# A change to a kernel

A Trainium2 kernel in raw Bass for eight cores. Each change is traced through the code before it is run; then its result is given, and at the end why.

## The inputs

From the reference program:

~~~python
kernel_name = 'mk_prb_d1_jaxref_1024_64761f'
def setup_inputs(seed: int = 0):
    np.random.seed(seed)
    _w = jnp.asarray
    def _L0_attn_setup():
        import jax, jax.numpy as jnp
        import numpy as np
        key = jax.random.key(seed)
        ks = jax.random.split(key, 5)
        B, T, D = (4, 4096, 1024)
        x = jax.random.normal(ks[0], (B, T, D), dtype=jnp.float32)
        Wqkv = jax.random.normal(ks[1], (D, 3 * D), dtype=jnp.float32) * D ** (-0.5)
        bqkv = jax.random.normal(ks[2], (3 * D,), dtype=jnp.float32) * 0.02
        Wout = jax.random.normal(ks[3], (D, D), dtype=jnp.float32) * D ** (-0.5)
        bout = jax.random.normal(ks[4], (D,), dtype=jnp.float32) * 0.02
        return {'x': x, 'Wqkv': Wqkv, 'bqkv': bqkv, 'Wout': Wout, 'bout': bout}
    _L0_attn_in = _L0_attn_setup()
    def _L0_ffn_setup():
        import jax, jax.numpy as jnp
        import numpy as np
        D_IN, D_HID = (1024, 4096)
        def _ternary(key, shape):
            return jax.random.randint(key, shape, -1, 2).astype(jnp.float32)
        def _tlin(x, w, s):
            return jnp.einsum('bsi,oi->bso', x, w) * s
        key = jax.random.key(seed)
        ks = jax.random.split(key, 12)
        inv = lambda fan: 1.0 / np.sqrt(fan).astype(np.float32)
        return {'x': jax.random.normal(ks[0], (4, 2048, D_IN), dtype=jnp.float32), 'w1_w': _ternary(ks[1], (D_HID, D_IN)), 'w1_s': jax.random.uniform(ks[2], (D_HID,), dtype=jnp.float32) * inv(D_IN), 'w2_w': _ternary(ks[3], (D_HID, D_IN)), 'w2_s': jax.random.uniform(ks[4], (D_HID,), dtype=jnp.float32) * inv(D_IN), 'h1_w': _ternary(ks[5], (D_HID, D_HID)), 'h1_s': jax.random.uniform(ks[6], (D_HID,), dtype=jnp.float32) * inv(D_HID), 'h2_w': _ternary(ks[7], (D_HID, D_HID)), 'h2_s': jax.random.uniform(ks[8], (D_HID,), dtype=jnp.float32) * inv(D_HID), 'w3_w': _ternary(ks[9], (D_IN, D_HID)), 'w3_s': jax.random.uniform(ks[10], (D_IN,), dtype=jnp.float32) * inv(D_HID)}
    _L0_ffn_in = _L0_ffn_setup()
    _d = {
        "L0_attn_x": _L0_attn_in["x"],
        "L0_attn_Wqkv": _L0_attn_in["Wqkv"],
        "L0_attn_bqkv": _L0_attn_in["bqkv"],
        "L0_attn_Wout": _L0_attn_in["Wout"],
        "L0_attn_bout": _L0_attn_in["bout"],
        "L0_ffn_w1_w": _L0_ffn_in["w1_w"],
        "L0_ffn_w1_s": _L0_ffn_in["w1_s"],
        "L0_ffn_w2_w": _L0_ffn_in["w2_w"],
        "L0_ffn_w2_s": _L0_ffn_in["w2_s"],
        "L0_ffn_h1_w": _L0_ffn_in["h1_w"],
        "L0_ffn_h1_s": _L0_ffn_in["h1_s"],
        "L0_ffn_h2_w": _L0_ffn_in["h2_w"],
        "L0_ffn_h2_s": _L0_ffn_in["h2_s"],
        "L0_ffn_w3_w": _L0_ffn_in["w3_w"],
        "L0_ffn_w3_s": _L0_ffn_in["w3_s"],
    }
    _x0 = _d["L0_attn_x"]
    _d["L0_attn_x"] = jax.random.normal(jax.random.fold_in(jax.random.key(seed), 1), (4, 4096, 1024), dtype=_x0.dtype)
    del _x0
    return _d
~~~

## The kernel

This version passes the check below. Parts that the changes do not touch are left out, as marked.

~~~python
import numpy as np
import ml_dtypes
import concourse.bass as bass
import concourse.mybir as mybir
from concourse.bass_utils import run_bass_kernel_spmd
from contextlib import ExitStack
F32 = mybir.dt.float32
BF16 = mybir.dt.bfloat16
F16 = mybir.dt.float16
AF = mybir.ActivationFunctionType
ALU = mybir.AluOpType
B, T, D, H = 4, 4096, 1024, 4096
NCORES = 8
TT = 1024
DC = D // 128
HC = H // 128
EPS = 1e-5
f32 = np.float32
TILES = [2, 3, 0, 1]
PIECES = [(0, 0, 512), (0, 512, 512), (1, 0, 1024), (2, 0, 1024), (3, 0, 1024)]
QP = (3, 4)
NORMS = [("k", 0), ("k", 1), ("k", 2), ("k", 3), ("q", 3), ("k", 4), ("q", 4)]
LAYER_GROUPS = [16, 16, 4]
LAYER_BASE = [0, 16, 32]
NG = 36
OPERAND = [
# ... lines 27 to 30 left out
RESULT = [{11: 7, 12: 8, 21: 9, 22: 10}, {11: 2, 12: 5, 21: 4, 22: 6}]
WO_FROM = 8
NR = 9
class Ring:
    def __init__(self):
        self.items = []
        self.at = {}
    def add(self, key):
        self.at[key] = len(self.items)
        self.items.append(key)
# ... lines 41 to 43 left out
        for kind in ("k", "q", "v"):
# ... lines 45 to 57 left out
def psum_order():
    place, before, last = {}, {}, {}
    def use(key, *banks):
        place[key] = banks
        before[key] = []
        for b in banks:
            if last.get(b) is not None and last[b] not in before[key]:
                before[key].append(last[b])
            last[b] = key
    def pair(n):
        return 2 * n, 2 * n + 1
    def stats(p):
        half = (p,) if p < 2 else (0, 1)
        use(("sum", p, 0), *[2 + h for h in half])
        use(("ssq", p, 0), *[4 + h for h in half])
    stats(0)
    for p, (_, lo, n) in enumerate(PIECES):
        half = (p,) if p < 2 else (0, 1)
        for oc in range(DC):
            if p < 2:
                use(("k", p, oc), (6, 7, 0, 1)[oc % 4])
            else:
                use(("k", p, oc), *pair((3, 0)[oc % 2]))
            if p < 4 and oc == (3 if p == 0 else 1):
                stats(p + 1)
        use(("kn", p, 0), *[4 + h for h in half])
        for oc in range(DC):
            if p in QP:
                use(("q", p, oc), *pair((3, 0, 1)[oc % 3]))
        if p in QP:
            use(("qn", p, 0), 2, 3)
        for oc in range(DC):
            if p < 2:
                use(("v", p, oc), (6, 7, 0, 1)[oc % 4])
            else:
                use(("v", p, oc), *pair((3, 0, 2 if p in QP else 1)[oc % 3]))
    for t in range(2):
        for n in range(HC):
            use(("w1", t, n), *pair((1, 2, 3, 0)[(2 * n) % 4]))
            use(("w2", t, n), *pair((1, 2, 3, 0)[(2 * n + 1) % 4]))
            if t == 0 and n % 2 and n // 2 >= WO_FROM:
                m = n - 1 - 2 * WO_FROM
                use(("wo", 0, m), *pair((1, 2, 3, 0)[m % 4]))
                use(("wo", 0, m + 1), *pair((1, 2, 3, 0)[(m + 1) % 4]))
        use(("st", t, 0), 0, 1)
        use(("st", t, 1), 2, 3)
    return place, before
def build_program():
    nc = bass.Bass("TRN2", target_bir_lowering=False, dynamic_dma_scratch_size=4096)
    x_hbm = nc.dram_tensor("x_fm", [D, T], F32, kind="ExternalInput").ap()
    wqkv = nc.dram_tensor("wqkv_t", [12, 128, 2048], F32, kind="ExternalInput").ap()
    wout = nc.dram_tensor("wout_t", [4, 128, 2048], F32, kind="ExternalInput").ap()
    w1 = nc.dram_tensor("w1_t", [16, 128, 2048], F32, kind="ExternalInput").ap()
    w2 = nc.dram_tensor("w2_t", [16, 128, 2048], F32, kind="ExternalInput").ap()
    h1 = nc.dram_tensor("h1_t", [64, 128, 2048], F32, kind="ExternalInput").ap()
    h2 = nc.dram_tensor("h2_t", [64, 128, 2048], F32, kind="ExternalInput").ap()
    w3 = nc.dram_tensor("w3_t", [16, 128, 2048], F32, kind="ExternalInput").ap()
    consts = nc.dram_tensor("consts", [128, 168], F32, kind="ExternalInput").ap()
    ones_h = nc.dram_tensor("ones_bf", [128, 128], BF16, kind="ExternalInput").ap()
    out_h = nc.dram_tensor("out_fm", [D, T // 2], F32, kind="ExternalOutput").ap()
    part_h = nc.dram_tensor("part_fm", [D, T // 2], F32).ap()
    xn1_h = nc.dram_tensor("xn1", [128, DC * TT], F16).ap()
    RING = ring_order()
    PLACE, BEFORE = psum_order()
    with ExitStack() as ctx:
        en = ctx.enter_context
        cst = en(nc.sbuf_tensor("cst", [128, 168], F32))
        ones_sb = en(nc.sbuf_tensor("ones_sb", [128, 128], BF16))
        kv_acc = en(nc.sbuf_tensor("kv_acc", [128, 8], F32))
        kvp = en(nc.sbuf_tensor("kvp", [128, 8], F32))
        blk = en(nc.sbuf_tensor("blk", [128, 11 * 8192], F16))
        ring = en(nc.sbuf_tensor("ring", [128, NR * 2048], F16))
        ta = en(nc.sbuf_tensor("ta", [128, 512], F32))
        tb = en(nc.sbuf_tensor("tb", [128, 512], F32))
        tu = en(nc.sbuf_tensor("tu", [128, 512], F32))
        ps = en(nc.psum_tensor("ps", [128, 4096], F32))
        BK, BV, BO, S1C, S2C, H1C, H2C, S3C = 8, 16, 24, 32, 64, 96, 128, 160
        def block(b, lo=0, n=8192):
            return blk[:, b * 8192 + lo:b * 8192 + lo + n]
        def chunk(b, c, n=1):
            return block(b, c * 512, n * 512)
        def f32_at(b, lo, n):
            return block(b, lo // 2, 2 * n).bitcast(F32)
        xs = [blk[:, j * 2048:(j + 1) * 2048].bitcast(F32) for j in range(10)]
        xb = [block(2, 4096 + j * 1024, 1024).bitcast(BF16) for j in range(2)]
# ... lines 143 to 155 left out
        xn_buf = [block(9), block(10)]
# ... lines 157 to 160 left out
        quads = blk[:, :].rearrange("p (b c t) -> p b c t", b=11, c=16)
        def rows(buf, c, n=TT):
            return buf[:, c * n:(c + 1) * n]
        def slot(pos, n=2048):
            return ring[:, (pos % NR) * 2048:(pos % NR) * 2048 + n]
        def area(key):
            banks = PLACE[key]
            return ps[:, banks[0] * 512:(banks[-1] + 1) * 512]
        def halves(key):
            return [ps[:, b * 512:(b + 1) * 512] for b in PLACE[key]]
        def seg(ap, p):
            _, lo, n = PIECES[p]
            return ap[:, lo:lo + n]
        def steps(ap, p):
            _, lo, n = PIECES[p]
            return [ap[:, c:c + 512] for c in range(lo, lo + n, 512)]
        def bank(k, G):
            n = {1: 0, 2: 0, 6: 1, 7: 1, 4: 1}.get(k, 2 + G % 2)
            return ps[:, n * 512:(n + 1) * 512]
        def sem(name):
            return en(nc.semaphore(name))
        s_ini, s_one = sem("s_ini"), sem("s_one")
        s_x = [sem(f"s_x{j}") for j in range(14)]
        s_w = [sem(f"s_w{j}") for j in range(NR)]
        s_xo = [sem(f"s_xo{j}") for j in range(4)]
        s_po = [sem(f"s_po{j}") for j in range(4)]
        s_save = sem("s_save")
        s_load = sem("s_load")
        s_pt = [sem(f"s_pt{j}") for j in range(8)]
        s_ot = [sem(f"s_ot{j}") for j in range(8)]
        s_sum, s_ssq, s_nrm, s_wo = sem("s_sum"), sem("s_ssq"), sem("s_nrm"), sem("s_wo")
        s_mm = {kind: sem("s_mm_" + kind) for kind in ("k", "q", "v", "w1", "w2")}
        s_P = {k: sem(f"s_P{k}") for k in range(1, 8)}
        s_take = {kind: sem("s_take_" + kind) for kind in ("k", "q", "v")}
        s_sqx, s_sqk = sem("s_sqx"), sem("s_sqk")
        s_u2, s_ln, s_rstd = sem("s_u2"), sem("s_ln"), sem("s_rstd")
        s_kln, s_rk, s_qln, s_rq = sem("s_kln"), sem("s_rk"), sem("s_qln"), sem("s_rq")
        s_sil, s_a = sem("s_sil"), sem("s_a")
        s_g = {q: sem(f"s_g{q}") for q in (11, 12, 21, 22)}
        s_set, s_xb, s_mean, s_var, s_ub = sem("s_set"), sem("s_xb"), sem("s_mean"), sem("s_var"), sem("s_ub")
        s_sqp, s_kp = sem("s_sqp"), sem("s_kp")
        s_na, s_xn, s_tp, s_tm, s_kv = sem("s_na"), sem("s_xn"), sem("s_tp"), sem("s_tm"), sem("s_kv")
        s_qs, s_qk, s_A, s_add = sem("s_qs"), sem("s_qk"), sem("s_A"), sem("s_add")
        s_S = {n: sem(f"s_S{n}") for n in range(1, 5)}
        s_T = {n: sem(f"s_T{n}") for n in range(1, 5)}
        s_b, s_u3, s_c22, s_c21, s_c12 = sem("s_b"), sem("s_u3"), sem("s_c22"), sem("s_c21"), sem("s_c12")
        s_y = {q: sem(f"s_y{q}") for q in (11, 12, 21, 22)}
        X_FILL = {}
        count = [0] * 10
        for p in range(5):
            for c in range(DC):
                if p < 2:
                    X_FILL[(p, c)] = (c - c % 2 if p else 10 + c // 2), 16
                    count[c] = 16 * (c % 2 == 0)
                else:
# ... lines 216 to 218 left out
        def x_slot(p, c):
            return xs[(PIECES[p][0] * DC + c) % 10]
        def x_landed(eng, p, c):
            j, value = X_FILL[(p, c)]
            eng.wait_ge(s_x[j], value)
            return seg(x_slot(p, c), p)
        def group_of(t, layer, j):
            return t * NG + LAYER_BASE[layer] + j
        def where(G):
            t, g = divmod(G, NG)
            layer = 0 if g < 16 else 1 if g < 32 else 2
            return t, layer, g - LAYER_BASE[layer]
        def result_count(G):
            t, layer, j = where(G)
            return t * 32 + LAYER_BASE[layer] + j + 1
        def y_count(G):
            t, layer, j = where(G)
            return t * 4 + j + 1
        def t_count(t, layer, q):
            return t * 12 + layer * 4 + q + 1
# ... lines 239 to 272 left out
        for pos, (kind, _, _) in enumerate(RING.items):
# ... lines 274 to 276 left out
        def landed(eng, key):
            pos = RING.at[key]
            eng.wait_ge(s_w[pos % NR], fills[pos])
            return slot(pos)
        def weight_source(kind, i, n):
            if kind in ("k", "q", "v"):
                return wqkv[{"q": 0, "k": 4, "v": 8}[kind] + n, :, :]
            if kind in ("w1", "w2", "wo"):
                return {"w1": w1, "w2": w2, "wo": wout}[kind][n, :, :]
            quarter = ("A11", "A21", "A22", "A12").index(kind)
            layer, j = where(n)[1:]
            return (h1, h2, w3)[layer][j * 4 + quarter, :, :]
        def pool_program(po):
            for pos, (kind, i, n) in enumerate(RING.items):
                if kind == "S1":
                    continue
                if pos == 0:
                    po.wait_ge(s_x[11], 16)
                if pos == 2:
                    po.wait_ge(s_x[4], 16)
                if pos >= NR:
                    po.wait_ge(*ring_done(pos - NR))
                    if RING.items[pos - NR][0] == "S1":
                        po.wait_ge(s_S[2], ring_done(pos - NR)[1])
                po.dma_start(out=slot(pos), in_=weight_source(kind, i, n)).then_inc(s_w[pos % NR], 16)
        def out_rows(j, q):
            return j + (4 if q in (21, 22) else 0)
        Y = [(t, j, q) for t in range(2) for j in range(4) for q in (11, 22, 21, 12)]
        Y_AT = {key: n for n, key in enumerate(Y)}
        def y_place(t, j, q):
            r, col = out_rows(j, q), t * TT + (512 if q in (12, 22) else 0)
            return slice(r * 128, (r + 1) * 128), slice(col, col + 512)
        def sp_program(sp):
            sp.dma_start(out=ones_sb[:, :], in_=ones_h).then_inc(s_one, 16)
            for p in range(2):
                if p == 1:
                    sp.dma_start(out=cst[:, :], in_=consts).then_inc(s_ini, 16)
                    sp.wait_ge(s_x[12], 16)
                t0 = TILES[0] * TT + p * 512
                for c in range(0, DC, 2):
                    sp.dma_start(out=blk[:, c * 2048:(c + 2) * 2048].bitcast(F32).rearrange("p (c t) -> p c t", c=2)
                                 [:, :, p * 512:(p + 1) * 512],
                                 in_=x_hbm[c * 128:(c + 2) * 128, t0:t0 + 512].rearrange("(c p) t -> p c t", c=2)
                                 ).then_inc(s_x[X_FILL[(p, c)][0]], 16)
            for p in range(2, 5):
                i = PIECES[p][0]
                for c in range(DC):
                    n = i * DC + c
                    if n >= 10:
                        sp.wait_ge(s_xn, n - 9 + DC)
                    sp.dma_start(out=xs[n % 10], in_=x_hbm[c * 128:(c + 1) * 128, TILES[i] * TT:(TILES[i] + 1) * TT]
                                 ).then_inc(s_x[n % 10], 16)
            sp.wait_ge(s_xn, 5 * DC)
            sp.dma_start(out=xn1_h, in_=xn_buf[1]).then_inc(s_save, 16)
            sp.wait_ge(s_save, 16)
            sp.wait_ge(s_mm["v"], 5 * DC)
            def load_x(n):
                t, c = divmod(n, DC)
                if n >= 4:
                    sp.wait_ge(s_po[n % 4], 16 * (n // 4))
                sp.dma_start(out=xo[n % 4], in_=x_hbm[c * 128:(c + 1) * 128, t * TT:(t + 1) * TT]
                             ).then_inc(s_xo[n % 4], 16)
            for n in range(3):
                load_x(n)
            for n in range(2 * DC):
                t, c = divmod(n, DC)
                sp.wait_ge(s_add, n + 1)
                sp.dma_start(out=part_h[c * 128:(c + 1) * 128, t * TT:(t + 1) * TT], in_=xo[n % 4]
                             ).then_inc(s_po[n % 4], 16)
                if n + 3 < 2 * DC:
                    load_x(n + 3)
            for j in range(4):
                sp.wait_ge(s_po[j], 64)
            def load_part(n):
                t, j, q = Y[n]
                r, col = y_place(t, j, q)
                sp.dma_start(out=pt[n % 8], in_=part_h[r, col]).then_inc(s_pt[n % 8], 16)
            for t in range(2):
                sp.wait_ge(s_P[7], group_of(t, 1, 15) + 1)
                if t == 0:
                    sp.wait_ge(s_P[2], group_of(0, 1, 15) + 1)
                    sp.dma_start(out=xn_buf[0], in_=xn1_h).then_inc(s_load, 16)
                for n in range(16 * t, 16 * t + 8):
                    load_part(n)
                for n in range(16 * t, 16 * t + 16):
                    _, j, q = Y[n]
                    r, col = y_place(t, j, q)
                    sp.wait_ge(s_y[q], t * 4 + j + 1)
                    sp.dma_start(out=out_h[r, col], in_=ot[n % 8]).then_inc(s_ot[n % 8], 16)
                    if n + 8 < 16 * t + 16:
                        load_part(n + 8)
            for j in range(8):
                sp.wait_ge(s_ot[j], 64)
        def pe_program(pe):
            def room(key):
                for old in BEFORE[key]:
                    if old[0] == "st":
                        products_taken(old)
                    else:
                        pe.wait_ge(*taken(old))
            def products_taken(key):
                last = group_of(key[1], 2, 3)
                if key[2] == 0:
                    pe.wait_ge(s_y[11], y_count(last))
                    pe.wait_ge(s_c21, last + 1)
                else:
                    pe.wait_ge(s_c12, last + 1)
            def stat_pair(p, j):
                J = p * 4 + j
                if j == 0:
                    room(("sum", p, 0))
                    room(("ssq", p, 0))
                pe.wait_ge(s_xb, J + 1)
                for out, src in zip(halves(("sum", p, 0)), steps(xb[J % 2], p)):
                    m = pe.matmul(out, ones_sb[:, :], src, start=(j == 0), stop=(j == 3))
                m.then_inc(s_sum, 1)
                pe.wait_ge(s_sqp, J + 1)
                for out, src in zip(halves(("ssq", p, 0)), steps(sq[J % 2], p)):
                    m = pe.matmul(out, ones_sb[:, :], src, start=(j == 0), stop=(j == 3))
                m.then_inc(s_ssq, 1)
            def norm_pair(kind, p, j):
                key = (kind + "n", p, 0)
                if j == 0:
                    room(key)
                J = NORMS.index((kind, p)) * 4 + j
                pe.wait_ge(s_kp, J + 1)
                for out, src in zip(halves(key), steps(kp[j], p)):
                    m = pe.matmul(out, ones_sb[:, :], src, start=(j == 0), stop=(j == 3))
                m.then_inc(s_nrm, 1)
            def out_tile(kind, p, oc):
                i = PIECES[p][0]
                w = landed(pe, (kind, i, oc // 2))
                room((kind, p, oc))
                for kc in range(DC):
                    if oc == 0 and kind == "k":
                        pe.wait_ge(s_xn, p * DC + kc + 1)
                    lo = kc * 256 + oc % 2 * 128
                    for out, src in zip(halves((kind, p, oc)), steps(rows(xn_buf[i % 2], kc), p)):
                        m = pe.matmul(out, w[:, lo:lo + 128], src, start=(kc == 0), stop=(kc == DC - 1))
                m.then_inc(s_mm[kind], 1)
            def first_tiles():
                for oc in range(4):
                    room(("k", 0, oc))
                w = [landed(pe, ("k", 0, oc // 2)) for oc in range(4)]
                for kc in range(DC):
                    if kc in (3, 5, 7):
                        stat_pair(1, kc // 2 - 1)
                    pe.wait_ge(s_xn, kc + 1)
                    for oc in range(4):
                        lo = kc * 256 + oc % 2 * 128
                        m = pe.matmul(halves(("k", 0, oc))[0], w[oc][:, lo:lo + 128],
                                      steps(rows(xn_buf[0], kc), 0)[0], start=(kc == 0), stop=(kc == DC - 1))
                        if kc == DC - 1:
                            m.then_inc(s_mm["k"], 1)
            def hidden1(t):
                xn = xn_buf[0]
                if t == 1:
                    pe.wait_ge(s_load, 16)
                for u in range(16):
                    a = landed(pe, ("w1", t, u))
                    b = landed(pe, ("w2", t, u))
                    for jo in range(2):
                        n = 2 * u + jo
                        for kind, w in (("w1", a), ("w2", b)):
                            p = halves((kind, t, n))
                            room((kind, t, n))
                            for kc in range(DC):
                                for h in range(2):
                                    m = pe.matmul(p[h], w[:, kc * 256 + jo * 128:kc * 256 + (jo + 1) * 128],
                                                  rows(xn, kc)[:, h * 512:(h + 1) * 512],
                                                  start=(kc == 0), stop=(kc == DC - 1))
                            m.then_inc(s_mm[kind], 1)
                    if t == 0 and u >= WO_FROM:
                        attention_out(*divmod(u - WO_FROM, 4))
            def attention_out(s, u):
                w = landed(pe, ("wo", s, u))
                for jo in range(2):
# ... lines 454 to 456 left out
                    for kc in range(DC):
                        if u == 0 and jo == 0:
                            pe.wait_ge(s_qk, s * DC + kc + 1)
                        for h in range(2):
                            m = pe.matmul(p[h], w[:, kc * 256 + jo * 128:kc * 256 + (jo + 1) * 128],
# ... lines 462 to 464 left out
            def product(k, G, w, first):
                t, layer, j = where(G)
                for kc in range(16):
                    if j == 0 and k in (1, 2, 3):
                        quad = {1: 11, 2: 21, 3: 22}[k]
                        if layer > 0:
                            pe.wait_ge(s_g[quad], t * 32 + LAYER_BASE[layer - 1] + kc + 1)
                        else:
                            pe.wait_ge(s_A, t * HC + 2 * kc + (1 if k == 1 else 2))
                    if j == 0 and k >= 4 and kc % 4 == 0:
                        pe.wait_ge(s_T[{4: 4, 5: 1, 6: 2, 7: 3}[k]], t_count(t, layer, kc // 4))
                    m = pe.matmul(bank(k, G), w[:, kc * 128:(kc + 1) * 128], chunk(OPERAND[layer][k], kc),
                                  start=(first and kc == 0), stop=(kc == 15),
                                  skip_group_check=not first)
                m.then_inc(s_P[k], 1)
            def finish(G):
                t, _, g = G // NG, 0, G % NG
                pe.wait_ge(s_u3, G + 1)
                product(4, G, slot(RING.at[("A22", t, g)]), False)
                pe.wait_ge(s_c22, G + 1)
                pe.wait_ge(s_S[4], G + 1)
                product(3, G, slot(RING.at[("A12", t, g)]), False)
# ... lines 487 to 510 left out
                product(2, G, landed(pe, ("A12", t, g)), False)
                pe.wait_ge(s_b, G + 1)
                pe.wait_ge(s_S[3], G + 1)
                product(7, G, slot(RING.at[("A21", t, g)]), False)
                if g == NG - 1:
                    finish(G)
            pe.wait_ge(s_one, 16)
            for j in range(4):
                stat_pair(0, j)
            first_tiles()
            stat_pair(1, 3)
            for oc in range(4, DC):
                out_tile("k", 0, oc)
            for oc in range(DC):
                out_tile("v", 0, oc)
                if oc >= 4:
                    norm_pair("k", 0, oc - 4)
            for p in range(1, 5):
                for oc in range(DC):
                    out_tile("k", p, oc)
                    if p < 4 and oc % 2:
                        stat_pair(p + 1, oc // 2)
                normed = "k"
                if p in QP:
                    for oc in range(DC):
                        out_tile("q", p, oc)
                        if oc < 4:
                            norm_pair("k", p, oc)
                    normed = "q"
                for oc in range(DC):
                    out_tile("v", p, oc)
                    if oc < 4:
                        norm_pair(normed, p, oc)
            for t in range(2):
                hidden1(t)
                for g in range(NG):
                    group(t * NG + g)
        def act_program(ac):
            def square_x(p, c):
                J = p * 4 + c // 2
                src = x_landed(ac, p, c)
                if c % 2 == 0 and J >= 2:
                    ac.wait_ge(s_ssq, J - 1)
                out = sq_odd[J % 2] if c % 2 else sq[J % 2]
                ac.activation(seg(out, p), src, AF.Square).then_inc(s_sqx, 1)
            def rstd(p):
                mean, r, u = seg(tmp_f, p), seg(rstd_b, p), seg(u_b, p)
                ac.wait_ge(s_mean, p + 1)
                ac.activation(u, mean, AF.Square).then_inc(s_u2, 1)
                ac.wait_ge(s_var, p + 1)
                ac.activation(r, r, AF.Ln, bias=f32(EPS)).then_inc(s_ln, 1)
                ac.wait_ge(s_ln, p + 1)
                ac.activation(r, r, AF.Exp, scale=f32(-0.5)).then_inc(s_rstd, 1)
            def take(kind, p, oc):
                i = PIECES[p][0]
                dst, bias0, value = {"k": (kbuf, BK, p * DC + oc + 1), "v": (vbuf, BV, p * DC + oc + 1),
                                     "q": (qbuf[i - 2], 0, (p - 3) * DC + oc + 1)}[kind]
                dst = seg(rows(dst, oc), p)
                if kind != "q" and i > 0:
                    ac.wait_ge(s_tp, (i - 1) * DC + oc + 1)
                ac.wait_ge(s_mm[kind], value)
                ac.activation(dst, area((kind, p, oc)), AF.Identity,
                              bias=cst[:, bias0 + oc:bias0 + oc + 1]).then_inc(s_take[kind], 1)
                if kind == "v":
                    return
                n, j = NORMS.index((kind, p)), oc // 2
                if oc % 2 == 0 and n > 0:
                    ac.wait_ge(s_nrm, n * 4 + j - 3)
                if oc % 2 and n * 4 + j > 0:
                    ac.wait_ge(s_kp, n * 4 + j)
                ac.wait_ge(s_take[kind], value)
                ac.activation(seg(kp_odd if oc % 2 else kp[j], p), dst, AF.Square).then_inc(s_sqk, 1)
            def inverse_norm(kind, p):
                dst, s_mid, s_out, value = {"k": (rstdn_b, s_kln, s_rk, p + 1),
                                            "q": (rq_b, s_qln, s_rq, p - 2)}[kind]
                dst = seg(dst, p)
                if kind == "k" and p > 1:
                    ac.wait_ge(s_kv, PIECES[p][0] * DC)
                if kind == "q" and p > 3:
                    ac.wait_ge(s_qs, DC)
                ac.wait_ge(s_nrm, NORMS.index((kind, p)) * 4 + 4)
                ac.activation(dst, area((kind + "n", p, 0)), AF.Ln).then_inc(s_mid, 1)
                ac.wait_ge(s_mid, value)
                ac.activation(dst, dst, AF.Exp, scale=f32(-0.5)).then_inc(s_out, 1)
            def gate(t):
                if t == 1:
                    ac.wait_ge(s_y[21], 4)
                    ac.wait_ge(s_y[12], 4)
                for n in range(HC):
                    v = t * HC + n
                    ac.wait_ge(s_mm["w1"], v + 1)
                    if n > 1:
                        ac.wait_ge(s_A, v - 1)
                    ac.activation(sil[n % 2], area(("w1", t, n)), AF.Silu,
                                  scale=cst[:, S1C + n:S1C + n + 1]).then_inc(s_sil, 1)
# ... lines 606 to 617 left out
            def rest(G):
                results(G, 22, tu[:, :], (s_c22, G + 1))
                results(G, 21, ta[:, :], (s_c21, G + 1))
            def group(G):
# ... lines 622 to 626 left out
                if g > 0:
                    if where(G - 1)[1] < 2:
                        ac.wait_ge(s_g[21], result_count(G - 1))
                    else:
                        ac.wait_ge(s_y[21], y_count(G - 1))
                else:
                    ac.wait_ge(s_A, (t + 1) * HC)
                ac.activation(ta[:, :], bank(1, G), AF.Identity).then_inc(s_a, 1)
                if g > 0:
                    results(G - 1, 12, tb[:, :], (s_c12, G))
                results(G, 11, bank(1, G), (s_P[2], G + 1))
            for c in range(DC):
                square_x(0, c)
            rstd(0)
            for c in range(DC):
                square_x(1, c)
            ac.wait_ge(s_ini, 16)
            for oc in range(DC):
                if oc == 3:
                    rstd(1)
                take("k", 0, oc)
            for oc in range(DC):
                take("v", 0, oc)
            inverse_norm("k", 0)
            for p in range(1, 5):
                for oc in range(DC):
                    take("k", p, oc)
                    if p < 4:
                        square_x(p + 1, oc)
                if p < 4:
                    rstd(p + 1)
                normed = "k"
                if p in QP:
                    for oc in range(DC):
                        take("q", p, oc)
                        if oc == 4:
                            inverse_norm("k", p)
                    normed = "q"
                for oc in range(DC):
                    take("v", p, oc)
                    if oc == 4:
                        inverse_norm(normed, p)
            for t in range(2):
                gate(t)
                for g in range(NG):
                    group(t * NG + g)
        def dve_program(ve):
            def stat_pair(p, j):
                J = p * 4 + j
                a = x_landed(ve, p, 2 * j)
                b = x_landed(ve, p, 2 * j + 1)
                if J >= 2:
                    ve.wait_ge(s_sum, J - 1)
                ve.tensor_tensor(seg(xb[J % 2], p), a, b, ALU.add).then_inc(s_xb, 1)
                ve.wait_ge(s_sqx, p * DC + 2 * j + 2)
                ve.tensor_tensor(seg(sq[J % 2], p), seg(sq[J % 2], p), seg(sq_odd[J % 2], p),
                                 ALU.add).then_inc(s_sqp, 1)
            def norm_pair(kind, p, j):
                n = NORMS.index((kind, p))
                ve.wait_ge(s_sqk, n * DC + 2 * j + 2)
                ve.tensor_tensor(seg(kp[j], p), seg(kp[j], p), seg(kp_odd, p), ALU.add).then_inc(s_kp, 1)
            def rstd(p):
                mean, r, u = seg(tmp_f, p), seg(rstd_b, p), seg(u_b, p)
                ve.wait_ge(s_sum, p * 4 + 4)
                if p:
                    ve.wait_ge(s_xn, p * DC)
                ve.tensor_scalar(mean, area(("sum", p, 0)), float(1.0 / D), None, ALU.mult).then_inc(s_mean, 1)
                ve.wait_ge(s_ssq, p * 4 + 4)
                ve.wait_ge(s_u2, p + 1)
                ve.scalar_tensor_tensor(r, area(("ssq", p, 0)), float(1.0 / D), u,
                                        ALU.mult, ALU.subtract).then_inc(s_var, 1)
                ve.wait_ge(s_rstd, p + 1)
                ve.tensor_mul(u, mean, r).then_inc(s_ub, 1)
                ve.wait_ge(s_ub, p + 1)
                if p >= 3:
                    ve.wait_ge(s_mm["v"], (p - 1) * DC)
            def normalise(p, c):
                k = p * DC + c
                a = seg(x_slot(p, c), p)
                ve.tensor_mul(a, a, seg(rstd_b, p)).then_inc(s_na, 1)
                ve.wait_ge(s_na, k + 1)
                ve.tensor_tensor(seg(rows(xn_buf[PIECES[p][0] % 2], c), p), a, seg(u_b, p),
                                 ALU.subtract).then_inc(s_xn, 1)
            def key_value(i, oc):
                j = i * DC + oc
                if oc == 0:
                    ve.wait_ge(s_rk, i + 2)
                ve.wait_ge(s_take["k"], j + 1 + DC)
                ve.wait_ge(s_take["v"], j + 1 + DC)
                if j:
                    ve.wait_ge(s_tm, j)
                ve.tensor_mul(prod, rows(kbuf, oc), rows(vbuf, oc)).then_inc(s_tp, 1)
                ve.wait_ge(s_tp, j + 1)
                ve.scalar_tensor_tensor(prod, prod, 1.0, rstdn_b, ALU.mult, ALU.mult,
                                        accum_out=kvp[:, oc:oc + 1]).then_inc(s_tm, 1)
                ve.wait_ge(s_tm, j + 1)
                ve.tensor_add(kv_acc[:, oc:oc + 1], kv_acc[:, oc:oc + 1], kvp[:, oc:oc + 1]).then_inc(s_kv, 1)
            def scale_by_norm(s):
                ve.wait_ge(s_rq, s + 1)
                for oc in range(DC):
                    ve.tensor_mul(rows(qbuf[s], oc), rows(qbuf[s], oc), rq_b).then_inc(s_qs, 1)
            def scale_by_kv():
                ve.wait_ge(s_kv, 4 * DC)
                ve.wait_ge(s_qs, 2 * DC)
                for s in range(2):
                    for oc in range(DC):
                        ve.tensor_scalar(rows(qbuf[s], oc), rows(qbuf[s], oc), kv_acc[:, oc:oc + 1], None,
                                         ALU.mult).then_inc(s_qk, 1)
            def t_sum(n, t, layer, q):
                o = OPERAND[layer]
                count = t_count(t, layer, q)
                if n == 1:
# ... lines 739 to 750 left out
            def gate(t):
                for n in range(HC):
                    v = t * HC + n
                    j, upper = divmod(n, 2)
                    ve.wait_ge(s_mm["w2"], v + 1)
                    ve.wait_ge(s_sil, v + 1)
                    o = OPERAND[0]
                    two = (o[2], o[3]) if upper else (o[1], o[5])
                    ve.scalar_tensor_tensor(quads[:, two[0]:two[1] + 1:two[1] - two[0], j, :],
                                            area(("w2", t, n)).rearrange("p (h t) -> p h t", h=2),
                                            cst[:, S2C + n:S2C + n + 1],
                                            sil[n % 2].rearrange("p (h t) -> p h t", h=2),
                                            ALU.mult, ALU.mult).then_inc(s_A, 1)
                    if t == 0 and upper and j < 8:
                        key_value(3, j)
                        if j == 7:
                            scale_by_kv()
                    sums = {8: 0, 9: 1, 11: 2, 15: 3} if t == 0 else {3: 0, 7: 1, 11: 2, 15: 3}
                    if upper and j in sums:
                        if t == 1 and j == 3:
                            for m in range(8):
                                ve.wait_ge(s_ot[m], 32)
                        ve.wait_ge(s_A, v + 1)
                        for m in range(1, 5):
                            t_sum(m, t, 0, sums[j])
                    if t == 0 and upper and j >= WO_FROM:
                        attention_out(2 * (j - WO_FROM))
            def attention_out(first):
                for n in range(first, first + 2):
                    ve.wait_ge(s_wo, n + 1)
                    ve.wait_ge(s_xo[n % 4], 16 * (n // 4 + 1))
                    c = n % DC
                    ve.scalar_tensor_tensor(xo[n % 4], area(("wo", 0, n)), cst[:, BO + c:BO + c + 1],
                                            xo[n % 4], ALU.add, ALU.add).then_inc(s_add, 1)
# ... lines 785 to 796 left out
            def rest_22(G):
                ve.wait_ge(s_P[7], G + 1)
                if G % NG > 0:
                    prev = G - 1
                    if where(prev)[1] < 2:
                        ve.wait_ge(s_g[22], result_count(prev))
                    else:
                        ve.wait_ge(s_y[22], y_count(prev))
                ve.tensor_tensor(tu[:, :], bank(7, G), ta[:, :], ALU.add).then_inc(s_u3, 1)
                ve.wait_ge(s_u3, G + 1)
                ve.tensor_tensor(tu[:, :], bank(5, G), tu[:, :], ALU.add).then_inc(s_c22, 1)
                output(G, 22, tu[:, :], (s_c22, G + 1))
            def rest_21_12(G):
                ve.wait_ge(s_P[4], G + 1)
                ve.tensor_tensor(ta[:, :], bank(4, G), ta[:, :], ALU.add).then_inc(s_c21, 1)
                output(G, 21, ta[:, :], (s_c21, G + 1))
                ve.wait_ge(s_P[3], G + 1)
                ve.tensor_tensor(tb[:, :], bank(3, G), tb[:, :], ALU.add).then_inc(s_c12, 1)
                output(G, 12, tb[:, :], (s_c12, G + 1))
            def group(G):
# ... lines 817 to 863 left out
                output(G, 11, bank(1, G), (s_P[2], G + 1))
                if j == 0 and layer > 0:
                    for q in range(2, 4):
                        t_sum(4, t, layer, q)
                if layer < 2 and j % 4 == 0 and j > 0:
                    ve.wait_ge(s_g[11], result_count(G - 1))
                    ve.wait_ge(s_g[12], result_count(G - 1))
                    t_sum(1, t, layer + 1, j // 4 - 1)
                if g == NG - 1:
                    rest_22(G)
                    rest_21_12(G)
            ve.memset(kv_acc[:, :], 0.0).then_inc(s_set, 1)
            ve.wait_ge(s_set, 1)
            for j in range(4):
                stat_pair(0, j)
            rstd(0)
            for c in range(DC):
                normalise(0, c)
                if c % 2:
                    stat_pair(1, c // 2)
            rstd(1)
            for c in range(DC):
                normalise(1, c)
                if c % 2:
                    norm_pair("k", 0, c // 2)
            for p in range(1, 5):
                for oc in range(DC):
                    if p > 1:
                        key_value(p - 2, oc)
                    if oc % 2:
                        if p < 4:
                            stat_pair(p + 1, oc // 2)
                        norm_pair("k", p, oc // 2)
                if p < 4:
                    rstd(p + 1)
                for c in range(DC):
                    if p < 4:
                        normalise(p + 1, c)
                    if p in QP and c % 2:
                        norm_pair("q", p, c // 2)
                if p in QP:
                    scale_by_norm(p - 3)
            ve.wait_ge(s_ini, 16)
# ... lines 907 to 917 left out
def _prep_shared(inp):
    a = {k: np.ascontiguousarray(np.asarray(v, dtype=np.float32)) for k, v in inp.items()}
    def in_out_tile(wT, n_uo):
        arr = wT.reshape(8, 128, n_uo, 256).transpose(2, 1, 0, 3)
        return np.ascontiguousarray(arr.reshape(n_uo, 128, 2048))
    def halves(w):
        return w.reshape(2, 16, 128, -1).transpose(1, 0, 2, 3).reshape(w.shape)
    def quarters(w):
        n = w.shape[0] // 256
        arr = w.reshape(2, n, 128, 2, 16, 128).transpose(1, 0, 3, 5, 4, 2)
        arr = arr.reshape(n, 4, 128, 2048)[:, [0, 2, 3, 1]]
        return np.ascontiguousarray(arr.reshape(n * 4, 128, 2048))
# ... lines 930 to 938 left out
    def by_half(s):
        return s.reshape(2, 16, 128).transpose(1, 0, 2).reshape(32, 128).T
# ... lines 941 to 951 left out
def _prep_x(x, core):
    b, h = core // 2, core % 2
    xt = np.asarray(x[b], dtype=np.float32).T
    own = xt[:, h * 2048:(h + 1) * 2048]
    other = xt[:, (1 - h) * 2048:(2 - h) * 2048]
    return np.ascontiguousarray(np.concatenate([own, other], axis=1))
# ... lines 958 to 974 left out
~~~

## The check

Each version is built for the chip and then run in the instruction-level simulator with its race detector on. The run must end, and the outputs must be finite and agree with the reference within bounds. A version can fail by a data race, a semaphore race, a deadlock, NaN or inf, wrong values, a read of memory that it has not written, or a refusal by the build. The simulator fills memory that was never written with NaN and refuses most reads of bytes that still belong to an earlier tile.

## Change 1, to the kernel above

~~~diff
--- before.py
+++ after.py
@@ -71,26 +71,32 @@
         use(("sum", p, 0), *[2 + h for h in half])
         use(("ssq", p, 0), *[4 + h for h in half])
     stats(0)
-    for p, (_, lo, n) in enumerate(PIECES):
-        half = (p,) if p < 2 else (0, 1)
+    for oc in range(DC):
+        use(("k", 0, oc), (6, 7, 0, 1)[oc % 4])
+        if oc == 3:
+            stats(1)
+    use(("kn", 0, 0), 4)
+    for oc in range(DC):
+        use(("k", 1, oc), (6, 7, 0, 1)[oc % 4])
+        if oc == 4:
+            stats(2)
+    for p in range(2):
         for oc in range(DC):
-            if p < 2:
-                use(("k", p, oc), (6, 7, 0, 1)[oc % 4])
-            else:
-                use(("k", p, oc), *pair((3, 0)[oc % 2]))
-            if p < 4 and oc == (3 if p == 0 else 1):
+            use(("v", p, oc), (6, 7, 0)[oc % 3])
+            if p == 0 and oc == 4:
+                use(("kn", 1, 0), 1)
+    for p in range(2, 5):
+        for oc in range(DC):
+            use(("k", p, oc), *pair((3, 0)[oc % 2]))
+            if p < 4 and oc == 2:
                 stats(p + 1)
-        use(("kn", p, 0), *[4 + h for h in half])
-        for oc in range(DC):
-            if p in QP:
-                use(("q", p, oc), *pair((3, 0, 1)[oc % 3]))
-        if p in QP:
-            use(("qn", p, 0), 2, 3)
-        for oc in range(DC):
-            if p < 2:
-                use(("v", p, oc), (6, 7, 0, 1)[oc % 4])
-            else:
-                use(("v", p, oc), *pair((3, 0, 2 if p in QP else 1)[oc % 3]))
+        for kind in "qv" if p in QP else "v":
+            for oc in range(DC):
+                use((kind, p, oc), *pair((3, 0, 2 if kind == "v" and p in QP else 1)[oc % 3]))
+                if oc == 2 and kind == ("q" if p in QP else "v"):
+                    use(("kn", p, 0), 4, 5)
+                if oc == 2 and kind == "v" and p in QP:
+                    use(("qn", p, 0), 2, 3)
     for t in range(2):
         for n in range(HC):
             use(("w1", t, n), *pair((1, 2, 3, 0)[(2 * n) % 4]))
@@ -124,7 +130,7 @@
         cst = en(nc.sbuf_tensor("cst", [128, 168], F32))
         ones_sb = en(nc.sbuf_tensor("ones_sb", [128, 128], BF16))
         kv_acc = en(nc.sbuf_tensor("kv_acc", [128, 8], F32))
-        kvp = en(nc.sbuf_tensor("kvp", [128, 8], F32))
+        kvp = en(nc.sbuf_tensor("kvp", [128, 32], F32))
         blk = en(nc.sbuf_tensor("blk", [128, 11 * 8192], F16))
         ring = en(nc.sbuf_tensor("ring", [128, NR * 2048], F16))
         ta = en(nc.sbuf_tensor("ta", [128, 512], F32))
@@ -197,7 +203,7 @@
         s_kln, s_rk, s_qln, s_rq = sem("s_kln"), sem("s_rk"), sem("s_qln"), sem("s_rq")
         s_sil, s_a = sem("s_sil"), sem("s_a")
         s_g = {q: sem(f"s_g{q}") for q in (11, 12, 21, 22)}
-        s_set, s_xb, s_mean, s_var, s_ub = sem("s_set"), sem("s_xb"), sem("s_mean"), sem("s_var"), sem("s_ub")
+        s_xb, s_mean, s_var, s_ub = sem("s_xb"), sem("s_mean"), sem("s_var"), sem("s_ub")
         s_sqp, s_kp = sem("s_sqp"), sem("s_kp")
         s_na, s_xn, s_tp, s_tm, s_kv = sem("s_na"), sem("s_xn"), sem("s_tp"), sem("s_tm"), sem("s_kv")
         s_qs, s_qk, s_A, s_add = sem("s_qs"), sem("s_qk"), sem("s_A"), sem("s_add")
@@ -311,7 +317,7 @@
             for p in range(2):
                 if p == 1:
                     sp.dma_start(out=cst[:, :], in_=consts).then_inc(s_ini, 16)
-                    sp.wait_ge(s_x[12], 16)
+                    sp.wait_ge(s_w[1], 16)
                 t0 = TILES[0] * TT + p * 512
                 for c in range(0, DC, 2):
                     sp.dma_start(out=blk[:, c * 2048:(c + 2) * 2048].bitcast(F32).rearrange("p (c t) -> p c t", c=2)
@@ -414,18 +420,18 @@
                     for out, src in zip(halves((kind, p, oc)), steps(rows(xn_buf[i % 2], kc), p)):
                         m = pe.matmul(out, w[:, lo:lo + 128], src, start=(kc == 0), stop=(kc == DC - 1))
                 m.then_inc(s_mm[kind], 1)
-            def first_tiles():
+            def first_tiles(p):
                 for oc in range(4):
-                    room(("k", 0, oc))
+                    room(("k", p, oc))
                 w = [landed(pe, ("k", 0, oc // 2)) for oc in range(4)]
                 for kc in range(DC):
-                    if kc in (3, 5, 7):
-                        stat_pair(1, kc // 2 - 1)
-                    pe.wait_ge(s_xn, kc + 1)
+                    if p == 1 and kc >= 4 and kc % 2 == 0:
+                        norm_pair("k", 0, kc // 2)
+                    pe.wait_ge(s_xn, p * DC + kc + 1)
                     for oc in range(4):
                         lo = kc * 256 + oc % 2 * 128
-                        m = pe.matmul(halves(("k", 0, oc))[0], w[oc][:, lo:lo + 128],
-                                      steps(rows(xn_buf[0], kc), 0)[0], start=(kc == 0), stop=(kc == DC - 1))
+                        m = pe.matmul(halves(("k", p, oc))[0], w[oc][:, lo:lo + 128],
+                                      steps(rows(xn_buf[0], kc), p)[0], start=(kc == 0), stop=(kc == DC - 1))
                         if kc == DC - 1:
                             m.then_inc(s_mm["k"], 1)
             def hidden1(t):
@@ -517,30 +523,49 @@
             pe.wait_ge(s_one, 16)
             for j in range(4):
                 stat_pair(0, j)
-            first_tiles()
+            first_tiles(0)
+            stat_pair(1, 0)
+            out_tile("k", 0, 4)
+            stat_pair(1, 1)
+            stat_pair(1, 2)
+            out_tile("k", 0, 5)
             stat_pair(1, 3)
+            out_tile("k", 0, 6)
+            out_tile("k", 0, 7)
+            norm_pair("k", 0, 0)
+            norm_pair("k", 0, 1)
+            first_tiles(1)
             for oc in range(4, DC):
-                out_tile("k", 0, oc)
-            for oc in range(DC):
-                out_tile("v", 0, oc)
-                if oc >= 4:
-                    norm_pair("k", 0, oc - 4)
-            for p in range(1, 5):
+                out_tile("k", 1, oc)
+                if oc % 2 == 0:
+                    stat_pair(2, oc // 2 - 2)
+            for p in range(2):
+                for oc in range(DC):
+                    out_tile("v", p, oc)
+                    if p == 0 and oc in (1, 3):
+                        stat_pair(2, oc // 2 + 2)
+                    if p == 0 and oc >= 4:
+                        norm_pair("k", 1, oc - 4)
+            for p in range(2, 5):
                 for oc in range(DC):
                     out_tile("k", p, oc)
-                    if p < 4 and oc % 2:
-                        stat_pair(p + 1, oc // 2)
+                    if p < 4 and oc in (2, 4, 6):
+                        stat_pair(p + 1, oc // 2 - 1)
                 normed = "k"
                 if p in QP:
                     for oc in range(DC):
                         out_tile("q", p, oc)
-                        if oc < 4:
-                            norm_pair("k", p, oc)
+                        if p < 4 and oc == 0:
+                            stat_pair(p + 1, 3)
+                        if 2 <= oc < 6:
+                            norm_pair("k", p, oc - 2)
                     normed = "q"
                 for oc in range(DC):
                     out_tile("v", p, oc)
-                    if oc < 4:
-                        norm_pair(normed, p, oc)
+                    if p not in QP and oc == 0:
+                        stat_pair(p + 1, 3)
+                    if 2 <= oc < 6:
+                        norm_pair(normed, p, oc - 2)
             for t in range(2):
                 hidden1(t)
                 for g in range(NG):
@@ -585,7 +610,7 @@
                                             "q": (rq_b, s_qln, s_rq, p - 2)}[kind]
                 dst = seg(dst, p)
                 if kind == "k" and p > 1:
-                    ac.wait_ge(s_kv, PIECES[p][0] * DC)
+                    ac.wait_ge(s_tm, PIECES[p][0] * DC)
                 if kind == "q" and p > 3:
                     ac.wait_ge(s_qs, DC)
                 ac.wait_ge(s_nrm, NORMS.index((kind, p)) * 4 + 4)
@@ -638,33 +663,46 @@
             for c in range(DC):
                 square_x(0, c)
             rstd(0)
-            for c in range(DC):
+            for c in range(4):
                 square_x(1, c)
             ac.wait_ge(s_ini, 16)
             for oc in range(DC):
-                if oc == 3:
+                if oc == 6:
                     rstd(1)
                 take("k", 0, oc)
+                if oc < 2:
+                    square_x(1, 2 * oc + 4)
+                    square_x(1, 2 * oc + 5)
+            inverse_norm("k", 0)
+            for oc in range(DC):
+                square_x(2, oc)
+                take("k", 1, oc)
             for oc in range(DC):
                 take("v", 0, oc)
-            inverse_norm("k", 0)
-            for p in range(1, 5):
+                if oc == 4:
+                    rstd(2)
+            inverse_norm("k", 1)
+            for oc in range(DC):
+                take("v", 1, oc)
+            for p in range(2, 5):
                 for oc in range(DC):
-                    take("k", p, oc)
                     if p < 4:
                         square_x(p + 1, oc)
-                if p < 4:
-                    rstd(p + 1)
+                    take("k", p, oc)
                 normed = "k"
                 if p in QP:
+                    if p < 4:
+                        rstd(p + 1)
                     for oc in range(DC):
                         take("q", p, oc)
-                        if oc == 4:
+                        if oc == 6:
                             inverse_norm("k", p)
                     normed = "q"
                 for oc in range(DC):
                     take("v", p, oc)
-                    if oc == 4:
+                    if p not in QP and oc == 0:
+                        rstd(p + 1)
+                    if oc == 6:
                         inverse_norm(normed, p)
             for t in range(2):
                 gate(t)
@@ -718,15 +756,17 @@
                 ve.tensor_mul(prod, rows(kbuf, oc), rows(vbuf, oc)).then_inc(s_tp, 1)
                 ve.wait_ge(s_tp, j + 1)
                 ve.scalar_tensor_tensor(prod, prod, 1.0, rstdn_b, ALU.mult, ALU.mult,
-                                        accum_out=kvp[:, oc:oc + 1]).then_inc(s_tm, 1)
-                ve.wait_ge(s_tm, j + 1)
-                ve.tensor_add(kv_acc[:, oc:oc + 1], kv_acc[:, oc:oc + 1], kvp[:, oc:oc + 1]).then_inc(s_kv, 1)
+                                        accum_out=kvp[:, j:j + 1]).then_inc(s_tm, 1)
             def scale_by_norm(s):
                 ve.wait_ge(s_rq, s + 1)
                 for oc in range(DC):
                     ve.tensor_mul(rows(qbuf[s], oc), rows(qbuf[s], oc), rq_b).then_inc(s_qs, 1)
             def scale_by_kv():
-                ve.wait_ge(s_kv, 4 * DC)
+                ve.wait_ge(s_tm, 4 * DC)
+                ve.tensor_add(kvp[:, 0:16], kvp[:, 0:16], kvp[:, 16:32]).then_inc(s_kv, 1)
+                ve.wait_ge(s_kv, 1)
+                ve.tensor_add(kv_acc[:, :], kvp[:, 0:8], kvp[:, 8:16]).then_inc(s_kv, 1)
+                ve.wait_ge(s_kv, 2)
                 ve.wait_ge(s_qs, 2 * DC)
                 for s in range(2):
                     for oc in range(DC):
@@ -872,28 +912,34 @@
                 if g == NG - 1:
                     rest_22(G)
                     rest_21_12(G)
-            ve.memset(kv_acc[:, :], 0.0).then_inc(s_set, 1)
-            ve.wait_ge(s_set, 1)
             for j in range(4):
                 stat_pair(0, j)
             rstd(0)
             for c in range(DC):
                 normalise(0, c)
-                if c % 2:
-                    stat_pair(1, c // 2)
+            for j in range(4):
+                stat_pair(1, j)
+            norm_pair("k", 0, 0)
+            norm_pair("k", 0, 1)
             rstd(1)
             for c in range(DC):
                 normalise(1, c)
-                if c % 2:
-                    norm_pair("k", 0, c // 2)
-            for p in range(1, 5):
+                if c in (1, 2):
+                    norm_pair("k", 0, c + 1)
+            for j in range(4):
+                stat_pair(2, j)
+                norm_pair("k", 1, j)
+            rstd(2)
+            for c in range(DC):
+                normalise(2, c)
+            for p in range(2, 5):
                 for oc in range(DC):
-                    if p > 1:
-                        key_value(p - 2, oc)
-                    if oc % 2:
-                        if p < 4:
-                            stat_pair(p + 1, oc // 2)
-                        norm_pair("k", p, oc // 2)
+                    key_value(p - 2, oc)
+                    if oc % 2 == 0 and p < 4:
+                        stat_pair(p + 1, oc // 2)
+                    if oc in (3, 5, 7):
+                        norm_pair("k", p, oc // 2 - 1)
+                norm_pair("k", p, 3)
                 if p < 4:
                     rstd(p + 1)
                 for c in range(DC):
~~~

### Trace

1. The hunks in order.
- `psum_order`: pieces 0 and 1 now use k0, k1, v0, v1. v0/v1 use banks 6,7,0; `kn0` is bank 4 and `kn1` bank 1. Later pieces move `stats`, `kn` and `qn` to after `oc == 2`.
- `kvp` grows from 8 to 32 F32 columns; `s_set` goes.
- SP waits on `s_w[1]` instead of `s_x[12]`.
- `first_tiles(p)` serves both pieces; the PE main order changes.
- ACT: `inverse_norm` waits on `s_tm` instead of `s_kv`; the main order changes.
- DVE: `key_value` writes `kvp[:, j:j + 1]` with no add. `scale_by_kv` folds. The memset goes and the main order changes.

2. PSUM placement, pieces 0 and 1. sum0=2, ssq0=4, k0 0..3 = 6,7,0,1, sum1=3, ssq1=5, k0 4..7 = 6,7,0,1, kn0=4 (after ssq0), k1 0..4 = 6,7,0,1,6, sum2=2,3, ssq2=4,5 (after kn0 and ssq1), k1 5..7 = 7,0,1. v0 0..4 = 6,7,0,6,7, kn1=1 (after k1 7), v0 5..7 = 0,6,7, and v1 starts at 6 after v0 6. PE must first touch each bank in this order. It issues `stat_pair(2, 0)` after k1 4 and `norm_pair("k", 1, 0)` after v0 4. Both match. `kn0` opens after k0 7 and ends inside `first_tiles(1)` at kc=6, before ssq2 takes bank 4. No two open groups share a bank.

3. SP and Pool start. SP waits for `s_w[1]` 16 before the piece 1 loads. Does Pool position 1 depend on those loads? Pool waits `s_x[11]` at position 0, filled by a piece 0 load, and `s_x[4]` only at position 2. No cycle. The next increment of `s_w[1]` is position 10, behind `ring_done(1)` (left out). k weights of tile 0 are also read for piece 1, whose x is loaded only after this SP wait. If the release covers that last use, the wait has one source.

4. Start-up across engines. ACT does squares (1,0..3), needing `s_ssq` 3 and 4, met by piece 0. PE finishes `first_tiles(0)` on `s_xn` 1..8. ACT takes k0 0, then square (1,4) waits `s_ssq` 5, from PE `stat_pair(1, 0)`. That needs squares 0,1 only. Square (1,6) waits 6: PE runs k0 4 (room: k0 0 taken), then `stat_pair(1, 1)`. ACT take k0 3 waits `s_kp` 1; DVE reaches `norm_pair("k", 0, 0)` after `stat_pair(1, 3)`, which needs `s_sqx` 16 (square (1,7), after take k0 1) and `s_sum` 6. All are met.

5. `rstd(1)`. Does ACT at oc=6 block something DVE needs? DVE norms (0,0) and (0,1) need `s_sqk` 2 and 4, from takes 0..3. It then waits `s_sum` 8; PE `stat_pair(1, 3)` follows k0 5, whose room is k0 1. ACT has taken 0..5 by then. Take 7 waits `s_kp` 3, given at `normalise(1, 1)`, which needs only take 5. Norm (0,3) at c=2 needs take 7. No cycle.

6. `first_tiles(1)`. Its rooms are k0 4..7. At kc=4 and 6 it calls norm pairs 2 and 3, `s_kp` 3 and 4. It reads the second 512 columns of `xn_buf[0]` after `s_xn` 9..16. ACT `inverse_norm("k", 0)` waits `s_nrm` 4, given at kc=6; DVE normalisation of piece 1 needs nothing beyond ACT's `rstd(1)`. The `kp[j]` reuse in take k1 2j waits `s_nrm` j+1, which is the PE read of that buffer.

7. Piece 1 with stats of piece 2. ACT square (2,4) waits `s_ssq` 9: PE k1 4 (room k1 0, already taken), then `stat_pair(2, 0)`. Square (2,6) waits 10: `stat_pair(2, 1)` after k1 6, room k1 2. DVE `stat_pair(2, 2)` needs square (2,5), which precedes take k1 5. Take 5 waits `s_kp` 6, from norm (1,1), needing take 3. Take 7 waits 7, from norm (1,2), needing take 5. Then `rstd(2)`: `s_sum` 12 follows v0 3, whose room is v0 0. ACT takes v0 0 before its `rstd(2)` at oc=4. kn1 is done after v0 7, before ACT's `inverse_norm("k", 1)`, and all v0 takes are already done. Closed.

8. Piece 2. DVE oc=0 runs `key_value(0, 0)`, needing `s_rk` 2 and `s_take` v 9, both ahead on ACT. `stat_pair(3, 0)` needs `s_sqx` 26; square (3,1) follows take k2 0, which needs `s_tp` 1, just made. Square (3,4) waits `s_ssq` 13; PE does it after k2 2, room k2 0. At oc=3 norm (2,0) needs take 1, and ACT take 3 needs it. At oc=6 `stat_pair(3, 3)` needs `s_sum` 14 and square (3,7). The latter comes before take 7. After the loop norm (2,3) needs take 7, then `rstd(3)` needs `s_sum` 16, given after v2 0. ACT reaches `rstd(3)` after that same take. v2 2 takes banks 2,3 after sum3; `s_mean` 4 needs no later PE work.

9. Piece 3. `stat_pair(4, 3)` follows q3 0 (room k3 6); ACT's `rstd(4)` stands before all q takes. PE does not need take q3 0 first, so it closes. Take q3 0 waits `s_nrm` 13, given after q3 2. Could q3 2 wait for that take? Its room is sum4, banks 2,3: no. Takes 2, 4 and 6 wait 14, 15, 16, given after q3 3, 4, 5, whose rooms are q3 0, 1, 2. v3 2 takes banks 4,5 after kn3, read by ACT after take q3 6 on `s_nrm` 16, after q3 5. qn3 takes 2,3 after q3 5.

10. Piece 4. No stats. Take k4 0 waits `s_nrm` 17, already past; DVE norms at oc 3, 5, 7 serve takes 3, 5, 7. q4 2 waits for qn3, read after take v3 6. `inverse_norm("q", 4)` waits `s_qs` 8 from `scale_by_norm(0)`. hidden1 banks 2..7,0,1 follow qn4 and v4 5, 6, 7.

11. `rstdn_b`. `inverse_norm` for p=2,3,4 waits `s_tm` 8, 16, 24. The last reader is the `scalar_tensor_tensor` that increments `s_tm`. The dropped add never read it.

12. `kvp` fold. j = i*8+oc runs 0..31, each column written once. `s_tm` 32 precedes the first add; columns 0..15 gain 16..31, giving tiles 0+2 and 1+3. `s_kv` 1 orders the second add, whose 8 columns fill `kv_acc`; `s_kv` 2 precedes its reads as scalars. Nothing read the memset value now. The new order of summation is fp32 rounding only. A wait on `s_kv` above 2 in an unprinted line would hang; none printed remains.

13. `xn_buf` and `xs`. DVE `rstd(3)` waits `s_mm["v"]` 16, both pieces of tile 0, before overwriting buffer 0; `rstd(4)` waits 24. x load n=18 waits `s_xn` 17, the reader of slot 8.

14. Space: 180224 + 36864 + 6144 + 672 + 256 + 32 + 128 = 224320 bytes. Of 229376 less the 4096-byte scratch about 225,100 are usable, so about 800 remain.

15. Left out: `ring_done`, `ring_order`, `taken` and the buffer aliases. On the printed lines counts, banks and orders agree in every phase. The riskiest access is PE writing ssq2 into banks 4,5 after kn0, closed by `room(("ssq", p, 0))` with `BEFORE` holding kn0 and ssq1. A pass is forecast, with the remaining risk in hidden aliases.

Verdict before the run: it passes the check (chance of passing: 87 in 100).

### Result

The version passed the check. It also gave the right result on a Trainium2 chip.

## Why change 1 passed

A near version deadlocked:

~~~text
DeadlockException: Deadlock detected!
simulate(): machine quiescent with 5 timeline(s) still parked — deadlock:
  Core 0: ACT waits for PE, PE waits for ACT.
  Core 0: ACT is stuck at I-17052 (EventSemaphore, just before kernel.py:575): s_ssq (Sem152) is 4 and must be >= 5. PE I-355 (Matmult, kernel.py:401) would add 1, but comes 12 instructions after I-343, where PE is stuck; 15 more instructions would add to it.
  Core 0: PE is stuck at I-343 (EventSemaphore, just before kernel.py:421): s_take_k (Sem167) is 0 and must be >= 1. ACT I-17063 (Activation, kernel.py:592) would add 1, but comes 11 instructions after I-17052, where ACT is stuck; 39 more instructions would add to it.
[cut]
~~~

From that version to this one:

~~~diff
--- before.py
+++ after.py
@@ -74,5 +74,5 @@
     for oc in range(DC):
         use(("k", 0, oc), (6, 7, 0, 1)[oc % 4])
-        if oc == 4:
+        if oc == 3:
             stats(1)
     use(("kn", 0, 0), 4)
@@ -525,7 +525,12 @@
                 stat_pair(0, j)
             first_tiles(0)
-            for oc in range(4, DC):
-                out_tile("k", 0, oc)
-                stat_pair(1, oc - 4)
+            stat_pair(1, 0)
+            out_tile("k", 0, 4)
+            stat_pair(1, 1)
+            stat_pair(1, 2)
+            out_tile("k", 0, 5)
+            stat_pair(1, 3)
+            out_tile("k", 0, 6)
+            out_tile("k", 0, 7)
             norm_pair("k", 0, 0)
             norm_pair("k", 0, 1)
@@ -659,5 +664,5 @@
                 square_x(0, c)
             rstd(0)
-            for c in range(DC):
+            for c in range(4):
                 square_x(1, c)
             ac.wait_ge(s_ini, 16)
@@ -666,4 +671,7 @@
                     rstd(1)
                 take("k", 0, oc)
+                if oc < 2:
+                    square_x(1, 2 * oc + 4)
+                    square_x(1, 2 * oc + 5)
             inverse_norm("k", 0)
             for oc in range(DC):
@@ -684,8 +692,8 @@
                 normed = "k"
                 if p in QP:
+                    if p < 4:
+                        rstd(p + 1)
                     for oc in range(DC):
                         take("q", p, oc)
-                        if p < 4 and oc == 0:
-                            rstd(p + 1)
                         if oc == 6:
                             inverse_norm("k", p)
~~~

The easiest place to break is the start of piece 1, where ACT and PE feed each other. The code's waits decide it. `square_x(1, 4)` has J = 6 and waits for `s_ssq` 5, which is the first `stat_pair(1, 0)` result. `out_tile("k", 0, 4)` reuses bank 6 and needs `take("k", 0, 0)`.

The near version ran `for c in range(DC)` on ACT before any take, and PE ran `out_tile("k", 0, 4)` before `stat_pair(1, 0)`. Its message shows both ends: `s_ssq` is 4 and must reach 5, while `s_take_k` is 0 and must reach 1.

Now ACT stops at `for c in range(4)`, takes tile 0, then squares 4 and 5, takes tile 1, then squares 6 and 7. By the printed waits this alone removes the cycle (not run). Moving `stat_pair(1, 0)` ahead would not be enough alone, since `square_x(1, 6)` needs `s_ssq` 6 from `stat_pair(1, 1)`, which follows tile 4.

A second cycle was likely waiting in the near version (not run). `take("q", 3, 0)` waits for `s_nrm` 13, and `kn3` needs the banks of `ssq4`. If the left-out `taken` frees them at `s_var`, DVE needs `s_u2` from ACT's `rstd(4)`, which stood behind that take. It now stands first.

The trace in hindsight. The forecast was right. Step 4 decided it: it follows `s_ssq` 5 and 6 and the takes between them, exactly where the near version stopped. Recounted, its semaphore counts and banks hold, but one clause of step 6 is too strong: DVE's `normalise(1, 3)` and later stand behind `norm_pair("k", 0, 3)`, which needs take k0 7, and ACT runs that take after `rstd(1)`. It is harmless, as step 5 names that wait and the take precedes `inverse_norm("k", 0)`. Step 9 is thin: it tests the room of q3 2 but not that of `kn3`, banks 4,5, held by `ssq4`. It does state the order that closes this, "ACT's `rstd(4)` stands before all q takes". Bank releases rest on the left-out `taken`. Step 3 rests on `ring_done` and `ring_order`, and the fold in step 12 on no unseen wait on `s_kv`. Step 14's remainder of about 800 bytes assumes the scratch is charged per partition. The pass and the chip result settle these doubts for this version.

To carry over. When squares, statistics and PSUM takes are reordered across two in-order streams, write each stream's waits in issue order and check that no square ahead of a take needs a matmul that stands behind that take's bank reuse. Check the norm group's banks in the same way.
